# A change to a kernel

A Trainium2 kernel in raw Bass. Each change is traced through the code before it is run; then its result is given, and at the end why.

## The inputs

From the reference program:

~~~python
kernel_name = 'mk_gps_d2_gnn_r16_1d46fa'
~~~

The reference program's inputs, by name, type and shape:

~~~text
x: float32 [3125, 256]
src: int32 [100000]
dst: int32 [100000]
L0_gnn_W_ae: float32 [256, 512]
L0_gnn_b_ae: float32 [512]
L0_gnn_W1: float32 [512, 512]
L0_gnn_b1: float32 [512]
L0_gnn_W2: float32 [512, 256]
L0_gnn_b2: float32 [256]
L0_mix_Wq: float32 [256, 256]
L0_mix_Wkv: float32 [512, 256]
L0_mix_Wproj: float32 [256, 256]
L0_mix_bproj: float32 [256]
L0_ffn_W_gat: float32 [256, 16]
L0_ffn_att_src: float32 [4, 4]
L0_ffn_att_dst: float32 [4, 4]
L0_ffn_b_gat: float32 [16]
L0_ffn_ln_gamma: float32 [16]
L0_ffn_ln_beta: float32 [16]
L0_ffn_W1: float32 [4, 256, 512]
L0_ffn_b1: float32 [4, 512]
L0_ffn_W2: float32 [4, 512, 256]
L0_ffn_b2: float32 [4, 256]
L0_ffn_edge_index: int32 [2, 65536]
L1_gnn_W1: float32 [256, 256]
L1_gnn_W2: float32 [256, 256]
L1_mix_Wqkv: float32 [768, 256]
L1_mix_bqkv: float32 [768]
L1_mix_Wproj: float32 [256, 256]
L1_mix_bproj: float32 [256]
L1_mix_temperature: float32 [1, 8, 1, 1]
L1_ffn_Wr: float32 [256, 8]
L1_ffn_br: float32 [8]
L1_ffn_W1: float32 [8, 256, 256]
L1_ffn_b1: float32 [8, 256]
L1_ffn_g1: float32 [8, 256]
L1_ffn_be1: float32 [8, 256]
L1_ffn_m1: float32 [8, 256]
L1_ffn_v1: float32 [8, 256]
L1_ffn_W2: float32 [8, 256, 256]
L1_ffn_b2: float32 [8, 256]
L1_ffn_g2: float32 [8, 256]
L1_ffn_be2: float32 [8, 256]
L1_ffn_m2: float32 [8, 256]
L1_ffn_v2: float32 [8, 256]
L1_ffn_Wo: float32 [8, 256, 256]
L1_ffn_bo: float32 [8, 256]
~~~

## The kernel

This version passes the check below. Parts that the changes do not touch are left out, as marked.

~~~python
from contextlib import ExitStack, contextmanager
import concourse.bass as bass
from concourse import mybir
ALU = mybir.AluOpType
ACT = mybir.ActivationFunctionType
F32 = mybir.dt.float32
F32R = mybir.dt.float32r
# ... lines 8 to 13 stand in the diff
N = 3125
C = 256
T = 25
P = N // T
G = 5
TG = T // G
NG = TG * P
HALVES = ((0, 313), (313, 312))
HID = 512
E = 100000
CHUNKS = 782
# ... lines 25 to 30 stand in the diff
LN_EPS = 1e-5
ROUND = 12582912.0
WIDE = 128 * T
EXPERTS0 = 4
# ... lines 35 to 37 left out
OWN = N // 125
SLOTS = 128
LISTROWS = ELIST // SLOTS + 125 + 1
LIST2 = LISTROWS * SLOTS
OWNERS = 125
SORT_PER_TILE = 4
SORT_PER_GROUP = 14
KEYS1 = OWN + 1
# ... lines 46 to 48 left out
ACCS = 20
# ... lines 50 to 52 left out
X = DH + 1
def graph_kernel(nc, a, out):
    with ExitStack() as top:
        part_sems = []
        def sem(name):
            part_sems.append(nc.alloc_semaphore(name=name))
            return part_sems[-1]
# ... lines 60 to 67 left out
        ps = top.enter_context(nc.psum_tensor("ps", [128, 8, 512], F32))
        psflat = ps[:].rearrange("p b n -> p (b n)")
        adjacency = dram("adjacency", (T, 128, N))
        ranges_dram = dram("ranges_dram", (OWNERS, 2))
# ... lines 72 to 93 left out
        class Steps:
# ... lines 95 to 110 left out
            def loop(self, count, each):
                before = self.base + self.n
                with self.eng.Fori(0, count) as i:
                    self.base, self.n = i * each + before, 0
                    yield i
                    assert self.n == each, self.n
                self.base, self.n = count * each + before, 0
        def alone(eng, signal, value):
            eng.wait_ge(signal, value)
            eng.sem_inc(waits_met, 1)
# ... lines 121 to 147 left out
        class Places:
            def __init__(self, tag, nkeys, key, scans, places, q):
                self.key, self.scans, self.places = key, scans, places
                self.masks = [q(f"{tag}_mask{i}", [128, EW], I16) for i in range(2)]
# ... lines 152 to 162 left out
            def count(self, step, first, pairs):
                with step.loop(pairs, 2) as pair:
                    for i in range(2):
                        k = ds(pair * 2 + (first + i), 1)
                        step.late(nc.vector.tensor_scalar(self.junk[i][:], self.key[:], iota_k[:, k], None, ALU.is_equal,
# ... lines 168 to 173 left out
            def offsets(self, dve, step, bank, padded=None):
# ... lines 175 to 180 left out
                else:
                    step(nc.vector.tensor_scalar(padded[:], self.cnt[:], SLOTS / 2 - 0.5, 1.0 / SLOTS, ALU.add, ALU.mult))
                    step(nc.vector.tensor_scalar(padded[:], padded[:], ROUND, ROUND, ALU.add, ALU.subtract))
                    step(nc.vector.tensor_scalar(padded[:], padded[:], float(SLOTS), None, ALU.mult))
                step(nc.vector.tensor_tensor_scan(self.first[:], padded[:], padded[:], 0.0, ALU.add, ALU.max))
                step(nc.vector.tensor_tensor(self.first[:], self.first[:], padded[:], ALU.subtract))
                step(nc.vector.tensor_tensor(self.offs[:], ps[:, bank, 0:self.nkeys], self.first[:], ALU.add))
            def place(self, step, k):
                for i in range(2):
                    step.late(nc.vector.tensor_scalar(self.masks[i][:], self.key[:], iota_k[:, ds(k + i, 1)], None,
                                                      ALU.is_equal), 1)
# ... lines 192 to 200 left out
        def scatter_to(pool, start, stop, idx, val, idx_buf, val_buf, dst, limit, staged, scattered):
            def group(g):
# ... lines 203 to 210 left out
            if start == 0:
                group(0)
                start = 1
            with pool.Fori(start, stop) as g:
                alone(pool, scattered, g * 512)
                group(g)
            pool.wait_ge(scattered, stop * 512)
        with ExitStack() as phase:
            def s(name, shape, dt=F32):
# ... lines 220 to 230 stand in the diff
                def q(name, shape, dt=F32):
                    return prep.enter_context(nc.sbuf_tensor(name, shape, dt))
                src_i = q("src_i", [128, CHUNKS_PAD], I32)
                dst_i = q("dst_i", [128, CHUNKS_PAD], I32)
                srcf = q("srcf", [128, CHUNKS_PAD])
                dstf = q("dstf", [128, CHUNKS_PAD])
                src_hi = q("src_hi", [128, CHUNKS_PAD])
                dst_hi = q("dst_hi", [128, CHUNKS_PAD])
                neg_hi = q("neg_hi", [128, CHUNKS_PAD])
                chunk_max = q("chunk_max", [128, CHUNKS_PAD])
                chunk_nmin = q("chunk_nmin", [128, CHUNKS_PAD])
                chunk_iota = q("chunk_iota", [128, CHUNKS_PAD])
                touched = q("touched", [128, CHUNKS_PAD])
                work = q("work", [128, CHUNKS_PAD])
# ... lines 245 to 248 left out
                ranges_f = q("ranges_f", [1, OWNERS, 2])
                runs_sum = q("runs_sum", [1, OWNERS])
                runs_row = q("runs_row", [1, OWNERS])
# ... lines 252 to 273 left out
                def _(sp):
# ... lines 275 to 289 left out
                    sp.dma_start(ranges_dram, rng[0:OWNERS, :]).then_inc(range_out, 16)
# ... lines 291 to 293 left out
                    sp.wait_ge(filled, 48 + 16 * -(-LISTROWS // 128))
                @block.gpsimd
                def _(pool):
                    def iota(out, pattern, base, mult):
# ... lines 298 to 305 stand in the diff
                    nc.gpsimd.memset(tri[:], 1.0).then_inc(made, 1)
                    nc.gpsimd.memset(loop_blocks[:], 0.0).then_inc(made, 1)
                    iota(fill[:], [[0, EW]], DROPPED, 0)
                    iota(fill2[:], [[0, 672]], 31, 0)
                    nc.gpsimd.memset(no_sums[:], 0.0).then_inc(made, 1)
# ... lines 311 to 317 stand in the diff
                    nc.gpsimd.partition_all_reduce(chunk_max[:], dst_hi[:], 128, RMAX).then_inc(reduced, 1)
                    nc.gpsimd.partition_all_reduce(chunk_nmin[:], neg_hi[:], 128, RMAX).then_inc(reduced, 1)
                @block.tensor
                def _(pe):
# ... lines 322 to 324 left out
                def _(dve):
                    step = Steps(dve, dve_step)
                    def quotient(out, in_, d):
                        step(nc.vector.tensor_scalar(out, in_, -(d // 2), 1.0 / d, ALU.add, ALU.mult))
                        step(nc.vector.tensor_scalar(out, out, ROUND, ROUND, ALU.add, ALU.subtract))
                    dve.wait_ge(landed, 64)
                    dve.wait_ge(made, 13)
                    step(nc.vector.memset(own_ident[:], 0.0))
                    for k in range(TG):
                        own_cols = slice(k * OWN, (k + 1) * OWN)
                        step(nc.vector.tensor_copy(own_ident[:, k, own_cols], ident[:, own_cols]))
                    step(nc.vector.tensor_scalar(srcf[:], src_i[:], float(N - 1), None, ALU.min))
                    step(nc.vector.tensor_copy(dstf[:], dst_i[:]))
                    quotient(src_hi[:], srcf[:], P)
                    quotient(dst_hi[:], dstf[:], OWN)
                    step(nc.vector.tensor_scalar(neg_hi[:], dst_hi[:], -1.0, None, ALU.mult))
                    dve.sem_inc(keyed, 1)
                    step(nc.vector.scalar_tensor_tensor(src_low[:], src_hi[:], float(-P), srcf[:], ALU.mult, ALU.add))
                    step(nc.vector.scalar_tensor_tensor(edge_key[:], dstf[:], float(T), src_hi[:], ALU.mult, ALU.add))
                    step(nc.vector.scalar_tensor_tensor(edge_key[:], dst_hi[:], float(4096 - OWN * T), edge_key[:],
                                                        ALU.mult, ALU.add))
                    dve.wait_ge(reduced, 2)
                    step(nc.vector.tensor_scalar(touched[:], chunk_nmin[:], neg_col[:], None, ALU.is_ge))
                    step(nc.vector.scalar_tensor_tensor(touched[:], chunk_max[:], tile_col[:], touched[:],
                                                        ALU.is_ge, ALU.mult))
                    step(nc.vector.scalar_tensor_tensor(work[:], touched[:], -4096.0, chunk_iota[:],
                                                        ALU.mult, ALU.add))
                    step(nc.vector.tensor_reduce(rng[:, 0:1], work[:], AX.X, ALU.min))
                    step(nc.vector.tensor_scalar(rng[:, 0:1], rng[:, 0:1], 4096.0, float(CHUNKS), ALU.add, ALU.min))
                    step(nc.vector.scalar_tensor_tensor(work[:], chunk_iota[:], 1.0, touched[:], ALU.add, ALU.mult))
                    step(nc.vector.tensor_reduce(last[:], work[:], AX.X, ALU.max))
                    step(nc.vector.tensor_tensor(last[:], last[:], rng[:, 0:1], ALU.subtract))
                    step(nc.vector.tensor_scalar(last[:], last[:], 1.0 / RUN, (RUN - 1) / (2.0 * RUN), ALU.mult, ALU.add))
                    step(nc.vector.tensor_scalar(last[:], last[:], ROUND, ROUND, ALU.add, ALU.subtract))
                    step(nc.vector.tensor_scalar(rng[:, 1:2], last[:], 1.0, None, ALU.max))
                    dve.sem_inc(ranged, 1)
                    step(nc.vector.tensor_scalar(esrc[:], esrc_i[:], float(N - 1), None, ALU.min))
                    step(nc.vector.tensor_scalar(edst[:], edst_i[:], float(DROPPED), None, ALU.min))
                    quotient(emajor[:], edst[:], OWN)
                    step(nc.vector.scalar_tensor_tensor(ekey[:], emajor[:], float(-OWN), edst[:], ALU.mult, ALU.add))
                    step(nc.vector.tensor_scalar(emajor[:], edst[:], float(N), 64.0, ALU.is_ge, ALU.mult))
# ... lines 366 to 368 left out
                    sort1.begin(step, float(ELIST + 1))
# ... lines 370 to 377 left out
                    step(nc.vector.tensor_copy(runs_row[:], ranges_f[:, :, 1]))
                    step(nc.vector.tensor_tensor_scan(runs_sum[:], runs_row[:], runs_row[:], 0.0, ALU.add, ALU.max))
                    step(nc.vector.tensor_tensor(ranges_row[:, :, 2], runs_sum[:], runs_row[:], ALU.subtract))
                    step(nc.vector.tensor_copy(ranges_row[:, :, 3], runs_sum[:]))
# ... lines 382 to 390 stand in the diff
                val_buf = q("val_buf1", [128, 32], I32)
                deg_sqrt = q("deg_sqrt", [P, T])
                deg_most = q("deg_most", [128, 1])
                deg_all = q("deg_all", [128, 1])
# ... lines 395 to 402 stand in the diff
                staged = sem("stage1")
                scattered = sem("scatter1")
                parts_summed = sem("degree_summed")
                deg_ready = sem("deg_ready")
                sqrt_ready = sem("sqrt_ready")
                SUM_BANK = (0, 2, 4, 0, 2)
# ... lines 409 to 414 left out
                def ranges_of(engine, group):
                    why = "the ranges were clamped when they were made"
                    _, values = nc.values_load_multi_w_load_instructions(
                        ranges_row[0:1, ds(group, 1), :].rearrange("a g n -> a (g n)"), engines=[engine], min_val=0,
                        max_val=OWNERS * CHUNKS)
                    return (nc.s_assert_within(values[0], 0, CHUNKS, skip_runtime_bounds_check_because=why),
                            nc.s_assert_within(values[1], 1, CHUNKS // RUN + 1, skip_runtime_bounds_check_because=why),
                            values[2],
                            nc.s_assert_within(values[3], 1, OWNERS * CHUNKS, skip_runtime_bounds_check_because=why))
                @block.vector
                def _(dve):
                    nc.vector.memset(counts[:], 0.0).then_inc(prepared, 1)
                    nc.vector.memset(hot_src[:], 1.0).then_inc(prepared, 1)
                    dve.wait_ge(prepared, 2)
                    with dve.Fori(0, T) as tile:
# ... lines 430 to 447 stand in the diff
                    dve.wait_ge(sqrt_ready, 1)
                    nc.vector.reciprocal(dinv[:], deg_sqrt[:])
                    nc.vector.memset(deg_most[:], 0.0).then_inc(most_ready, 1)
                    dve.wait_ge(most_ready, 1)
                    nc.vector.tensor_reduce(deg_most[0:P, :], deg_sqrt[:], AX.X, ALU.max).then_inc(most_ready, 1)
                    dve.wait_ge(most_reduced, 1)
# ... lines 454 to 477 stand in the diff
                def _(act):
                    act.wait_ge(prepared, 2)
# ... lines 480 to 493 stand in the diff
                @block.sync
                def _(sp):
                    with sp.Fori(0, T) as tile:
# ... lines 497 to 503 stand in the diff
                    sp.wait_ge(parts_in, 16)
        class Parts:
            def __init__(self, tag, stack):
# ... lines 507 to 511 left out
            def write(self, step, j, t, rows):
# ... lines 513 to 515 left out
                nc.vector.tensor_tensor(self.lo[:, ds(t, 1), :].rearrange("p t c -> p (t c)"), whole, lead.bitcast(F32),
                                        ALU.subtract)
                return nc.vector.tensor_copy(self.hi[:, ds(t, 1), :].rearrange("p t c -> p (t c)"), lead.bitcast(F32))
        def layer_norm(tag, xnT, u=None, parts=None, spill=False, pool_program=None):
            with ExitStack() as phase, nc.Block() as block:
                def s(name, shape, dt=F32):
                    return phase.enter_context(nc.sbuf_tensor(f"{tag}_{name}", shape, dt))
# ... lines 523 to 539 left out
                def _(dve):
# ... lines 541 to 545 left out
                    step(nc.vector.tensor_tensor(diff[:], stats[:, :, 1], stats[:, :, 4], ALU.subtract))
# ... lines 547 to 796 left out
        class SecondSort:
            def __init__(self, stack):
                def q(name, shape, dt=F32):
                    return stack.enter_context(nc.sbuf_tensor(name, shape, dt))
# ... lines 801 to 818 left out
            def begin(self, dve):
# ... lines 820 to 824 left out
                step(nc.vector.tensor_scalar(self.owner[:], self.dsts[:], -(OWN // 2), 1.0 / OWN, ALU.add, ALU.mult))
                step(nc.vector.tensor_scalar(self.owner[:], self.owner[:], ROUND, ROUND, ALU.add, ALU.subtract))
                step(nc.vector.scalar_tensor_tensor(self.dsts[:], self.owner[:], float(-OWN), self.dsts[:],
# ... lines 828 to 831 left out
                self.places.begin(step, float(LIST2 + 1))
            def turn_columns(self, pe):
                nc.tensor.matmul(ps[0:OWNERS, 7, 0:1], self.padded[0:1, 0:OWNERS], ones[0:1, 0:1], start=True, stop=True)
                nc.tensor.matmul(ps[0:OWNERS, 7, 2:3], self.places.first[0:1, 0:OWNERS], ones[0:1, 0:1], start=True,
                                 stop=True).then_inc(self.columns, 1)
            def finish(self, dve):
# ... lines 838 to 842 left out
                step(nc.vector.tensor_scalar(blocks2[0:OWNERS, :], ps[0:OWNERS, 7, 0:1], 1.0 / SLOTS, None, ALU.mult))
                step(nc.vector.tensor_scalar(start2[0:OWNERS, :], ps[0:OWNERS, 7, 2:3], 1.0 / SLOTS, None, ALU.mult))
# ... lines 845 to 847 left out
                step(nc.vector.tensor_scalar(self.most[:], self.most[:], ROUND, ROUND, ALU.add, ALU.subtract))
# ... lines 849 to 859 left out
        with ExitStack() as layer:
# ... lines 861 to 863 left out
            with ExitStack() as conv:
# ... lines 865 to 871 left out
                with ExitStack() as phase, nc.Block() as block:
                    def s(name, shape, dt=F32):
                        return phase.enter_context(nc.sbuf_tensor(name, shape, dt))
# ... lines 875 to 894 left out
                    def _(pe):
                        pe.wait_ge(landed, 80)
                        sort.turn_columns(pe)
                        with pe.Fori(0, G) as g:
                            piece = 0
                            for first, n in HALVES:
                                for m in range(4):
                                    pe.wait_ge(piece_out, g * 16 + (piece + 1))
                                    o = ps[:, piece % 2, 0:n]
                                    cols = slice(m * 128, (m + 1) * 128)
                                    for c in range(2):
                                        nc.tensor.matmul(o, w_ae[:, c, cols], aggT[:, c, ds(g * NG + first, n)],
                                                         start=(c == 0), stop=False)
                                    nc.tensor.matmul(o, b_ae[0:1, cols], sT[0:1, ds(g * NG + first, n)],
                                                     start=False, stop=True).then_inc(piece_done, 1)
                                    piece += 1
                            for half, (first, n) in enumerate(HALVES):
                                for m in range(4):
                                    pe.wait_ge(piece_out, g * 16 + max(piece + 1, 4 * half + 6))
# ... lines 914 to 926 left out
                    def _(act):
                        act.wait_ge(landed, 80)
                        act.sem_inc(piece_out, 2)
                        with act.Fori(0, G) as g:
                            piece = 0
                            for stage in range(2):
                                for first, n in HALVES:
                                    for m in range(4):
# ... lines 935 to 938 left out
                                        else:
                                            ins = nc.scalar.activation(h1T[:, m, first:first + n],
                                                                       ps[:, piece % 2, 0:n], ACT.Sigmoid,
                                                                       bias=b1[:, m:m + 1])
# ... lines 943 to 963 left out
                with ExitStack() as phase, nc.Block() as block:
# ... lines 965 to 994 left out
                    def _(act):
# ... lines 996 to 999 left out
                        def group(g, last):
# ... lines 1001 to 1010 left out
                        with act.Fori(0, G - 1) as g:
                            group(g, False)
                        group(G - 1, True)
                        act.wait_ge(xn_landed, 16)
            with ExitStack() as mix:
# ... lines 1016 to 1019 left out
                with ExitStack() as phase, nc.Block() as block:
                    def s(name, shape, dt=F32):
                        return phase.enter_context(nc.sbuf_tensor(name, shape, dt))
# ... lines 1023 to 1050 left out
                    def _(pool):
# ... lines 1052 to 1055 left out
                        for h in range(4):
                            w = slice(h * DH, (h + 1) * DH)
# ... lines 1058 to 1138 left out
                with ExitStack() as phase, nc.Block() as block:
                    def s(name, shape, dt=F32):
                        return phase.enter_context(nc.sbuf_tensor(name, shape, dt))
# ... lines 1142 to 1183 left out
                    def _(dve):
# ... lines 1185 to 1188 left out
                        with step.loop(G, 8) as g:
# ... lines 1190 to 1200 left out
                            nc.vector.tensor_tensor(x_g, x_g, bproj[:].unsqueeze(1).to_broadcast([P, TG, C]),
# ... lines 1202 to 1210 left out
        with ExitStack() as layer:
            xnT = layer.enter_context(nc.sbuf_tensor("xnT1", [128, 2, N], F32))
            layer_norm("ln1", xnT, pool_program=lambda pool: second_scatter(pool, 15, 16))
            with ExitStack() as phase, nc.Block() as block:
                def s(name, shape, dt=F32):
                    return phase.enter_context(nc.sbuf_tensor(name, shape, dt))
# ... lines 1217 to 1242 left out
                def _(pe):
                    pe.wait_ge(landed, 48)
                    with pe.Fori(0, G) as g:
                        for half, (first, n) in enumerate(HALVES):
                            pe.wait_ge(piece_out, g * 2 + (half + 1))
                            for c in range(2):
                                last = nc.tensor.matmul(ps[0:16, half, 0:n], w_gat[:, c, :],
# ... lines 1250 to 1257 left out
                def _(act):
                    act.sem_inc(piece_out, 2)
                    with act.Fori(0, G) as g:
                        for half, (first, n) in enumerate(HALVES):
                            act.wait_ge(piece_done, g * 2 + (half + 1))
                            nc.scalar.activation(hT[:, first:first + n], ps[0:16, half, 0:n],
                                                 ACT.Copy).then_inc(piece_out, 1)
                @block.vector
                def _(dve):
# ... lines 1267 to 1276 left out
                    for side in range(2):
                        step(nc.vector.tensor_tensor(prod[:], table[:, :, 0:16],
                                                     att[:, side:side + 1, :].to_broadcast([P, T, 16]), ALU.mult))
# ... lines 1280 to 1282 left out
            with ExitStack() as routed:
                sums_got = routed.enter_context(nc.sbuf_tensor("sums_got", [128, OWN, ACCS], F32))
                with ExitStack() as phase, nc.Block() as block:
                    def s(name, shape, dt=F32):
                        return phase.enter_context(nc.sbuf_tensor(name, shape, dt))
# ... lines 1288 to 1311 left out
                    sums = s("gsums", [128, ACCS, SLOTS + 1])
                    sums_out = s("sums_out", [128, SLOTS, ACCS])
                    upto = s("upto", [128, OWN, SLOTS])
                    terms = s("terms", [128, 16, SLOTS])
                    ends = s("ends", [128, OWN])
                    ends_part = s("ends_part", [128, OWN])
                    own_iota = s("own_iota", [128, OWN])
                    end_i = s("end_i", [128, OWN], I32)
# ... lines 1320 to 1332 left out
                    def look_up(dve, step, n, q):
                        step(nc.vector.tensor_tensor(over[:], block_f[:], blocks2[:], ALU.is_ge))
                        step(nc.vector.tensor_tensor(row_f[:], start2[:], block_f[:], ALU.add))
                        step(nc.vector.scalar_tensor_tensor(row_f[:], over[:], float(2 * LISTROWS), row_f[:],
                                                            ALU.mult, ALU.add))
                        step(nc.vector.tensor_scalar(row_i[:], row_f[:], float(LISTROWS - 1), None, ALU.min))
# ... lines 1339 to 1344 left out
                    def sum_up(dve, step, b, q):
                        step(nc.vector.tensor_tensor(over[:], block_g[:], blocks2[:], ALU.is_ge))
                        step(nc.vector.tensor_tensor(row_out_f[:], start2[:], block_g[:], ALU.add))
                        step(nc.vector.scalar_tensor_tensor(row_out_f[:], over[:], float(2 * LISTROWS), row_out_f[:],
# ... lines 1349 to 1351 left out
                        step(nc.vector.tensor_tensor(same[:], place[:, 1:SLOTS + 1], place[:, 0:SLOTS], ALU.is_equal))
                        step(nc.vector.tensor_scalar(head_bias[:], same[:], -1.0, BIG, ALU.add, ALU.mult))
                        step(nc.vector.tensor_scalar(first_edge[:], same[:], -1.0, 1.0, ALU.mult, ALU.add))
                        step(nc.vector.tensor_tensor(
                            upto[:], place[:, 1:SLOTS + 1].unsqueeze(1).to_broadcast([128, OWN, SLOTS]),
                            own_iota[:].unsqueeze(2).to_broadcast([128, OWN, SLOTS]), ALU.is_le))
                        step(nc.vector.tensor_reduce(ends_part[:], upto[:], AX.X, ALU.add))
# ... lines 1359 to 1373 left out
                        step(nc.vector.tensor_tensor(gap[:], peak[:, :, 0:SLOTS], peak[:, :, 1:SLOTS + 1], ALU.subtract))
                        step(nc.vector.tensor_scalar(gap[:], gap[:], 0.0, None, ALU.min))
                        step(nc.vector.tensor_tensor(leaky[:], leaky[:], peak[:, :, 1:SLOTS + 1], ALU.subtract))
# ... lines 1377 to 1379 left out
                        step(nc.vector.tensor_tensor(decay[:], decay[:], same[:].unsqueeze(1).to_broadcast([128, 4, SLOTS]),
                                                     ALU.mult))
                        for h in range(4):
                            step(nc.vector.tensor_tensor(
                                terms[:, 4 * h:4 * h + 4, :],
                                fetched[:, q, :, 4 * h:4 * h + 4].rearrange("p n e -> p e n"),
                                weight_in[:, h:h + 1, :].to_broadcast([128, 4, SLOTS]), ALU.mult))
                        for n in range(ACCS):
                            h = n // 4 if n < 16 else n - 16
                            term = terms[:, n, :] if n < 16 else weight_in[:, h, :]
                            step(nc.vector.tensor_tensor_scan(sums[:, n, 1:SLOTS + 1], decay[:, h, :], term,
                                                              sums[:, n, 0:1], ALU.mult, ALU.add))
                        step(nc.vector.tensor_copy(sums[:, :, 0:1], sums[:, :, SLOTS:SLOTS + 1]))
                        dve.wait_ge(out_stored, b * 16 + 16)
                        step(nc.vector.tensor_copy(row_out_i[:], row_out_f[:]))
                        step(nc.vector.tensor_copy(sums_out[:], sums[:, :, 1:SLOTS + 1].rearrange("p n s -> p s n")))
                        dve.sem_inc(out_ready, 1)
                    @block.vector
                    def _(dve):
                        step = Steps(dve, dve_step)
                        for buf, v in ((block_f, 0.0), (block_g, 0.0), (place, -1.0), (dst_score, 0.0), (peak, -BIG),
                                       (sums, 0.0), (ends, 0.0), (sums_out, 0.0), (row_out_f, float(2 * LISTROWS))):
# ... lines 1402 to 1411 left out
                        step(nc.vector.scalar_tensor_tensor(ends[:], start2[:].to_broadcast([128, OWN]), float(SLOTS), ends[:],
# ... lines 1413 to 1416 left out
                    def _(pool):
                        nc.gpsimd.iota(own_iota[:], [[1, OWN]], base=0, channel_multiplier=0,
# ... lines 1419 to 1446 left out
                        for d in range(OWN):
# ... lines 1448 to 1450 left out
                        pool.wait_ge(ends_got, 16 * OWN)
# ... lines 1452 to 1491 left out
                    def _(pe):
                        with pe.Fori(0, EXPERTS0 // 2) as pair:
                            for i in range(2):
                                alone(pe, w_landed[i], pair * 48 + 48)
                                with pe.Fori(0, G) as g:
                                    run = pair * (2 * G) + g + i * G
                                    piece = 0
                                    for first, n in HALVES:
                                        for m in range(4):
                                            pe.wait_ge(piece_out, run * 8 + (piece + 1))
# ... lines 1502 to 1508 left out
                                    pe.wait_ge(piece_out, run * 8 + 10)
                                    for j in range(TG):
                                        alone(pe, rows_out, run * TG + (j + 1))
# ... lines 1512 to 1520 left out
                    def _(act):
# ... lines 1522 to 1530 left out
                        with act.Fori(0, EXPERTS0) as e:
                            with act.Fori(0, G) as g:
                                piece = 0
                                for first, n in HALVES:
                                    for m in range(4):
                                        alone(act, piece_done, e * (8 * G) + g * 8 + (piece + 1))
                                        nc.scalar.activation(hT[:, m, first:first + n], ps[:, piece % 2, 0:n], ACT.Gelu,
                                                             bias=b1[:, ds(e, 1), m]).then_inc(piece_out, 1)
# ... lines 1539 to 1549 left out
                with ExitStack() as own, nc.Block() as gates_block:
                    def q(name, shape, dt=F32):
                        return own.enter_context(nc.sbuf_tensor(name, shape, dt))
                    affine = q("gat_affine", [128, 3, 16])
                    den = q("g_den", [128, OWN, 4])
                    rden = q("g_rden", [128, OWN, 4])
                    feat = q("g_feat", [128, OWN, 16])
# ... lines 1557 to 1576 left out
                    def _(sp):
# ... lines 1578 to 1581 left out
                        sp.dma_start(gates_dram.rearrange("(p d) e -> p (d e)", d=OWN),
                                     own_gates[0:N // OWN, :, :].rearrange("p d e -> p (d e)")).then_inc(gates_out, 16)
# ... lines 1584 to 1670 left out
        with ExitStack() as layer:
# ... lines 1672 to 1679 left out
                    def s(name, shape, dt=F32):
                        return phase.enter_context(nc.sbuf_tensor(name, shape, dt))
# ... lines 1682 to 1761 left out
            with ExitStack() as mix:
# ... lines 1763 to 1779 left out
                with ExitStack() as phase, nc.Block() as block:
                    def s(name, shape, dt=F32):
                        return phase.enter_context(nc.sbuf_tensor(name, shape, dt))
# ... lines 1783 to 1908 left out
                    def _(act):
# ... lines 1910 to 1923 left out
                        for two in range(HEADS // 2):
                            to = scores_kv[:, two, 0:8 * X].rearrange("p (h k e) -> p h k e", h=2, k=4)
                            sums = ps[:, two, 0:8 * X].rearrange("p (h k e) -> p h k e", h=2, k=4)
                            nc.scalar.activation(to[:, :, 0, :], sums[:, :, 0, :], ACT.Copy, scale=factors[:, 0:1])
                            nc.scalar.activation(to[:, :, 1:4, :], sums[:, :, 1:4, :], ACT.Copy, scale=1.0 / N)
                            for h in range(2):
                                cols = slice((8 + h) * X, (9 + h) * X)
# ... lines 1931 to 1981 left out
                with ExitStack() as phase, nc.Block() as block:
                    def s(name, shape, dt=F32):
                        return phase.enter_context(nc.sbuf_tensor(name, shape, dt))
# ... lines 1985 to 2013 left out
                    def _(pe):
                        def turn(g, i):
# ... lines 2016 to 2019 left out
                            for k in range(4):
                                chunk = four * 4 + k
# ... lines 2022 to 2060 left out
                    def _(dve):
# ... lines 2062 to 2083 left out
                        def group(g, last):
# ... lines 2085 to 2095 left out
                    def s(name, shape, dt=F32):
                        return phase.enter_context(nc.sbuf_tensor(name, shape, dt))
# ... lines 2098 to 2161 left out
        with ExitStack() as layer:
# ... lines 2163 to 2165 left out
            norm_shift = layer.enter_context(nc.sbuf_tensor("norm_shift", [128, 2, EXPERTS1, 2], F32))
            layer_norm("ln3", xnT)
            with ExitStack() as phase, nc.Block() as block:
                def s(name, shape, dt=F32):
                    return phase.enter_context(nc.sbuf_tensor(name, shape, dt))
# ... lines 2171 to 2198 left out
                def _(pe):
                    pe.wait_ge(landed, 16 * LOADS)
                    with pe.Fori(0, G) as g:
                        for half, (first, n) in enumerate(HALVES):
                            pe.wait_ge(piece_out, g * 2 + (half + 1))
# ... lines 2204 to 2213 left out
                def _(act):
# ... lines 2215 to 2218 left out
                    with act.Fori(0, G) as g:
                        for half, (first, n) in enumerate(HALVES):
                            act.wait_ge(piece_done, g * 2 + (half + 1))
                            nc.scalar.activation(logitT[:, first:first + n], ps[0:EXPERTS1, half, 0:n], ACT.Identity,
                                                 bias=br[:, 0:1]).then_inc(piece_out, 1)
# ... lines 2224 to 2254 left out
            with ExitStack() as phase, nc.Block() as block:
                def s(name, shape, dt=F32):
                    return phase.enter_context(nc.sbuf_tensor(name, shape, dt))
# ... lines 2258 to 2286 left out
                def _(pe):
                    pe.sem_inc(w_used, 2)
                    with pe.Fori(0, EXPERTS1 // 2) as pair:
                        for i in range(2):
                            alone(pe, w_landed[i], pair * 48 + 48)
                            with pe.Fori(0, G) as g:
                                run = pair * (2 * G) + g + i * G
                                piece = 0
                                for stage in range(2):
                                    for half, (first, n) in enumerate(HALVES):
                                        for m in range(2):
                                            need = piece + 1 if stage == 0 else max(piece + 1, 2 * half + 4)
                                            pe.wait_ge(piece_out, run * 8 + need)
# ... lines 2300 to 2307 left out
                                for j in range(TG):
                                    pe.wait_ge(piece_out, run * 8 + (8 if (j + 1) * P <= HALVES[0][1] else 10))
                                    pe.wait_ge(rows_out, run * TG + (j + 1))
# ... lines 2311 to 2318 left out
                def _(act):
                    act.sem_inc(piece_out, 2)
                    with act.Fori(0, EXPERTS1) as e:
                        with act.Fori(0, G) as g:
                            piece = 0
                            for stage, hT in enumerate((h1T, h2T)):
                                for first, n in HALVES:
                                    for m in range(2):
                                        alone(act, piece_done, e * (8 * G) + g * 8 + (piece + 1))
                                        nc.scalar.activation(hT[:, m, first:first + n], ps[:, piece % 2, 0:n], ACT.Relu,
                                                             scale=norm_scale[:, stage, ds(e, 1), m],
                                                             bias=norm_shift[:, stage, ds(e, 1), m]).then_inc(piece_out, 1)
# ... lines 2331 to 2379 left out
    return run(nc, [feeds], core_ids=[0]).results[0]["out_0"]
~~~

## The check

Each version is built for the chip and then run in the instruction-level simulator with its race detector on. The run must end, and the outputs must be finite and agree with the reference within bounds. A version can fail by a data race, a semaphore race, a deadlock, NaN or inf, wrong values, a read of memory that it has not written, or a refusal by the build. The simulator fills memory that was never written with NaN and refuses most reads of bytes that still belong to an earlier tile. The race detector takes semaphore waits and drains, with what follows from them, as order. Queue order serves between TensorE's matmuls and transposes, except in the row-tile case below; on another engine it does not order a compute instruction's write after an earlier compute instruction's read, whatever the distance. It also counts as data races, when nothing orders them, two engines on one PSUM bank and 32-partition quadrant, reads included; two matmuls from different row tiles of one tiling mode into one bank and quadrant; and two Pool instructions in which different Q7 cores both read or both write the same 16 partitions, the cores being counted from each operand's start partition. A wait on an engine's compute instruction covers its earlier compute instructions. Most reads of SBUF or PSUM bytes last written under another tensor's name are refused, padding included.

## Change 1, to the kernel above

~~~diff
--- before.py
+++ after.py
@@ -8,6 +8,7 @@
 BF16 = mybir.dt.bfloat16
 I32 = mybir.dt.int32
 I16 = mybir.dt.int16
+F16 = mybir.dt.float16
 AX = mybir.AxisListType
 RMAX = bass.bass_isa.ReduceOp.max
 ds = bass.ds
@@ -25,6 +26,7 @@
 RUN = 4
 CHUNKS_PAD = CHUNKS + RUN
 GW = T * 25
+GH = (GW + 1) // 2
 HEADS = 8
 DH = C // HEADS
 LEAD = -4096
@@ -220,11 +222,11 @@
                 return phase.enter_context(nc.sbuf_tensor(name, shape, dt))
             pos1 = s("pos1", [128, EW], I32)
             val1 = s("val1", [128, EW], I32)
-            neg_group = s("neg_group", [128, OWNERS])
-            col_iota = s("col_iota", [128, GW], I16)
+            neg_group = s("neg_group", [128, OWNERS + 2])
+            col_iota = s("col_iota", [128, 2 * GH, RUN], F16)
             own_ident = s("own_ident", [128, TG, P + 1], BF16)
-            loop_blocks = s("loop_blocks", [128, T - 1 + TG * GW], BF16)
-            src_low = s("src_low", [128, CHUNKS_PAD])
+            loop_blocks = s("loop_blocks", [128, T + TG * GW], BF16)
+            src_low = s("src_low", [128, CHUNKS_PAD], F16)
             edge_key = s("edge_key", [128, CHUNKS_PAD])
             ranges_row = s("ranges_row", [1, OWNERS, 4], I32)
             with ExitStack() as prep, nc.Block() as block:
@@ -298,8 +300,8 @@
                         nc.gpsimd.iota(out, pattern, base=base, channel_multiplier=mult,
                                        allow_small_or_imprecise_dtypes=True).then_inc(made, 1)
                     iota(iota_k[:], [[1, KEYS2]], 0, 0)
-                    iota(neg_group[:], [[-4096, OWNERS]], 0, 0)
-                    iota(col_iota[:], [[1, GW]], 0, 0)
+                    iota(neg_group[:], [[-4096, OWNERS + 2]], 0, 0)
+                    iota(col_iota[:], [[1, 2 * GH], [0, RUN]], 0, 0)
                     iota(chunk_iota[:], [[1, CHUNKS_PAD]], 0, 0)
                     iota(tile_col[:], [[0, 1]], 0, 1)
                     iota(neg_col[:], [[0, 1]], 0, -1)
@@ -311,7 +313,7 @@
                     pool.wait_ge(made, 11)
                     nc.gpsimd.affine_select(out=tri[:], in_=tri[:], compare_op=ALU.is_gt, fill=0.0, base=0,
                                             pattern=[[1, 128]], channel_multiplier=-1).then_inc(made, 1)
-                    eye = loop_blocks[:, T - 1:].rearrange("p (d s) -> p d s", s=T)[:, :, 0]
+                    eye = loop_blocks[:, T - 1:T - 1 + TG * GW].rearrange("p (d s) -> p d s", s=T)[:, :, 0]
                     nc.gpsimd.affine_select(out=eye, in_=eye, compare_op=ALU.not_equal, fill=1.0, base=0,
                                             pattern=[[-1, P]], channel_multiplier=1).then_inc(made, 1)
                     pool.wait_ge(keyed, 1)
@@ -382,9 +384,10 @@
             with ExitStack() as build, nc.Block() as block:
                 def q(name, shape, dt=F32):
                     return build.enter_context(nc.sbuf_tensor(name, shape, dt))
-                hot_src = q("hot_src", [128, RUN, P + 1], BF16)
-                hot_key = q("hot_key", [128, RUN, GW], BF16)
-                counts = q("counts", [128, TG, GW])
+                hot_src = q("hot_src", [128, P + 1, RUN], BF16)
+                hot_key = [q(f"hot_key{half}", [128, GH, RUN], BF16) for half in range(2)]
+                key_in = q("key_in", [128, TG, CHUNKS_PAD], F16)
+                counts = q("counts", [128, TG, 2, GH])
                 degree_part = q("degree_part", [T, N])
                 degree_row = q("degree_row", [T, P])
                 idx_buf = q("idx_buf1", [128, 32], I32)
@@ -395,8 +398,10 @@
                 most_ready = sem("deg_most_ready")
                 most_reduced = sem("deg_most_reduced")
                 prepared = sem("counts_zeroed")
-                hot_ready = sem("hot_ready")
-                hot_used = sem("hot_used")
+                key_ready = sem("key_ready")
+                src_ready = sem("hot_src_ready")
+                half_ready = [sem(f"hot_key_ready{half}") for half in range(2)]
+                half_used = [sem(f"hot_key_used{half}") for half in range(2)]
                 group_out = sem("group_out")
                 stored = [sem(f"adj_stored{k}") for k in range(TG)]
                 parts_in = sem("degree_parts")
@@ -430,18 +435,22 @@
                         for k in range(TG):
                             group = tile * TG + k
                             first, runs, before, _ = ranges_of(mybir.EngineType.DVE, group)
+                            alone(dve, key_ready, group + 1)
                             with dve.Fori(0, runs) as i:
-                                for j in range(RUN):
-                                    chunk = nc.s_assert_within(
-                                        first + i * RUN + j, 0, CHUNKS_PAD - 1, skip_runtime_bounds_check_because=(
-                                            "a group's runs end with its last chunk, or a run after the first"))
-                                    n = before + i
-                                    dve.wait_ge(hot_used, n * RUN + (j + 1))
-                                    nc.vector.tensor_scalar(hot_src[:, j, 0:P], col_iota[:, 0:P],
-                                                            src_low[:, ds(chunk, 1)], None, ALU.is_equal)
-                                    nc.vector.tensor_scalar(hot_key[:, j, :], col_iota[:], edge_key[:, ds(chunk, 1)],
-                                                            neg_group[:, ds(group, 1)], ALU.subtract,
-                                                            ALU.is_equal).then_inc(hot_ready, 1)
+                                n = before + i
+                                chunk = nc.s_assert_within(
+                                    first + i * RUN, 0, CHUNKS_PAD - RUN, skip_runtime_bounds_check_because=(
+                                        "a group's runs end with its last chunk, or a run after the first"))
+                                def match(out, cols, keys):
+                                    return nc.vector.tensor_tensor(
+                                        out, col_iota[:, cols, :],
+                                        keys.unsqueeze(1).to_broadcast([128, cols.stop - cols.start, RUN]), ALU.is_equal)
+                                keys = key_in[:, k, ds(chunk, RUN)]
+                                alone(dve, half_used[0], n + 1)
+                                match(hot_key[0][:], slice(0, GH), keys).then_inc(half_ready[0], 1)
+                                alone(dve, half_used[1], n + 1)
+                                match(hot_src[:, 0:P, :], slice(0, P), src_low[:, ds(chunk, RUN)]).then_inc(src_ready, 1)
+                                match(hot_key[1][:], slice(GH, 2 * GH), keys).then_inc(half_ready[1], 1)
                     dve.wait_ge(parts_in, 16)
                     nc.vector.tensor_reduce(degree_row[:], degree_part[:].rearrange("t (d s) -> t d s", s=T), AX.X,
                                             ALU.add).then_inc(parts_summed, 1)
@@ -454,24 +463,27 @@
                     nc.vector.tensor_scalar(many_edges[:], deg_all[0:1, :], 60.0, None, ALU.is_gt)
                 @block.tensor
                 def _(pe):
-                    pe.sem_inc(hot_used, RUN)
+                    for half in range(2):
+                        pe.sem_inc(half_used[half], 1)
                     with pe.Fori(0, T) as tile:
                         for k in range(TG):
                             group = tile * TG + k
                             _, runs, before, _ = ranges_of(mybir.EngineType.PE, group)
-                            sums = psflat[0:P + 1, SUM_BANK[k] * 512:SUM_BANK[k] * 512 + GW]
+                            sums = [ps[0:P + 1, SUM_BANK[k] + half, 0:GH] for half in range(2)]
                             pe.wait_ge(group_out, group + (TG + 1 - SUM_BACK[k]))
-                            for b, e in ((0, 512), (512, GW)):
-                                nc.tensor.matmul(sums[:, b:e], own_ident[0:P, k, :],
-                                                 loop_blocks[0:P, ds(tile * -1 + (T - 1 + k * GW + b), e - b)],
+                            for half in range(2):
+                                nc.tensor.matmul(sums[half], own_ident[0:P, k, :],
+                                                 loop_blocks[0:P, ds(tile * -1 + (T - 1 + k * GW + half * GH), GH)],
                                                  start=True, stop=True, skip_group_check=True)
                             with pe.Fori(0, runs) as i:
-                                for j in range(RUN):
-                                    pe.wait_ge(hot_ready, (before + i) * RUN + (j + 1))
-                                    for b, e in ((0, 512), (512, GW)):
-                                        last = nc.tensor.matmul(sums[:, b:e], hot_src[:, j, :], hot_key[:, j, b:e],
+                                n = before + i
+                                pe.wait_ge(src_ready, n + 1)
+                                for half in range(2):
+                                    pe.wait_ge(half_ready[half], n + 1)
+                                    for j in range(RUN):
+                                        last = nc.tensor.matmul(sums[half], hot_src[:, :, j], hot_key[half][:, :, j],
                                                                 start=False, stop=True, skip_group_check=True)
-                                    last.then_inc(hot_used, 1)
+                                    last.then_inc(half_used[half], 1)
                     pe.wait_ge(parts_summed, 1)
                     nc.tensor.transpose(ps[0:P, 7, 0:T], degree_row[:], ident[0:T, 0:T]).then_inc(deg_ready, 1)
                 @block.scalar
@@ -480,14 +492,20 @@
                     act.sem_inc(group_out, TG)
                     for k in range(TG):
                         act.sem_inc(stored[k], 16)
+                    def key_of(group, k):
+                        nc.scalar.activation(key_in[:, k, :], edge_key[:], ACT.Identity,
+                                             bias=neg_group[:, ds(group, 1)]).then_inc(key_ready, 1)
+                    key_of(0, 0)
+                    key_of(1, 1)
                     with act.Fori(0, T) as tile:
                         for k in range(TG):
                             group = tile * TG + k
+                            key_of(group + 2, (k + 2) % TG)
                             _, _, _, upto = ranges_of(mybir.EngineType.Activation, group)
                             act.wait_ge(stored[k], tile * 16 + 16)
-                            alone(act, hot_used, upto * RUN + RUN)
-                            nc.scalar.activation(counts[0:P + 1, k, :],
-                                                 psflat[0:P + 1, SUM_BANK[k] * 512:SUM_BANK[k] * 512 + GW],
+                            alone(act, half_used[0], upto + 1)
+                            alone(act, half_used[1], upto + 1)
+                            nc.scalar.activation(counts[0:P + 1, k, :, :], ps[0:P + 1, SUM_BANK[k]:SUM_BANK[k] + 2, 0:GH],
                                                  ACT.Copy).then_inc(group_out, 1)
                     act.wait_ge(deg_ready, 1)
                     nc.scalar.activation(deg_sqrt[:], ps[0:P, 7, 0:T], ACT.Sqrt, bias=ones[0:P, 0:1]).then_inc(sqrt_ready, 1)
@@ -497,7 +515,7 @@
                         for k in range(TG):
                             alone(sp, group_out, tile * TG + (k + TG + 1))
                             sp.dma_start(adjacency[ds(tile, 1), :, k * GW:(k + 1) * GW].rearrange("a p n -> (a p) n"),
-                                         counts[:, k, :]).then_inc(stored[k], 16)
+                                         counts[:, k, :, :].rearrange("p h c -> p (h c)")[:, 0:GW]).then_inc(stored[k], 16)
                     for k in range(TG):
                         sp.wait_ge(stored[k], T * 16 + 16)
                     sp.dma_start(degree_part[:], adjacency[:, P, :]).then_inc(parts_in, 16)
~~~

### Trace

1. The diff, hunk by hunk.
- `F16` and `GH = (GW + 1) // 2` are added: GW = 625, GH = 313.
- `neg_group` grows to 127 columns, `col_iota` becomes [128, 626, 4] fp16, `loop_blocks` gains one column (3150), `src_low` becomes fp16.
- The two iotas follow the new shapes; `eye` is cut to `T - 1:T - 1 + TG * GW`.
- `hot_src` becomes [128, 126, 4]; `hot_key` splits into two [128, 313, 4] tiles; `key_in` [128, 5, 786] fp16 is new; `counts` is [128, 5, 2, 313].
- `hot_ready` and `hot_used` give way to `key_ready`, `src_ready`, `half_ready[0..1]`, `half_used[0..1]`.
- VectorE: three `tensor_tensor` matches per run of 4 chunks.
- TensorE: sums in banks `SUM_BANK[k] + half`, 313 columns each.
- ScalarE: `key_of` writes `key_in` two groups ahead; the copy waits on both `half_used`.
- SP: the store takes the first 625 of 626 columns.

2. Values. `edge_key = dst*25 + src_hi + dst_hi*(4096 - 625)`, which is `4096*dst_hi + 25*(dst - 25*dst_hi) + src_hi`. Adding `neg_group[group] = -4096*group` gives 0..624 for edges of the group, integers that fp16 holds exactly (up to 2048). For other groups the value is at least 4096 or at most 624 - 4096 = -3472, and rounding keeps it far from 0..625. `col_iota` 0..625 and `src_low` 0..124 are exact too, so matching is unchanged.

3. Range of `key_in`. Does the fp16 output overflow? For group 0, an edge with dst_hi = 16 gives 65536 or more, above the fp16 maximum of 65504, and for real edges dst_hi runs to 124 (about 508,000). `key_of` converts all 786 columns, so most entries of every `key_in` slot are out of range. The Trainium skill does not say whether that conversion saturates or gives inf. `is_equal` against inf gives 0, so no output becomes non-finite through it. The check as stated asks for finite outputs; an inf inside `key_in` is a possible stop, not a shown one.

4. Bounds. `key_of(group + 2, ...)` at the last group, 124, reads column 126 of 127. The `loop_blocks` slice starts at 24 - tile + 625k + 313*half. At tile 0, k = 4, half 1 it is 2837 and ends at 3150, the new width; `memset(loop_blocks[:], 0.0)` writes all of it. At tile 24, k = 0 it starts at 0. The extra column 625 is dropped by `[:, 0:GW]` in the store. `eye` again spans 3125 columns, 125 steps of 25. Each matmul output is 313 fp32, within one bank. `hot_src[:, P, :]` keeps the 1.0 of `memset(hot_src[:], 1.0)`, since matches write only `0:P`.

5. Counts on `half_used`. Each starts at 1 and gains 1 per run. VectorE at run n waits `half_used[0] >= n + 1`: run n - 1's half-0 matmuls are complete before `hot_key[0]` is overwritten. `hot_src` is written after `half_used[1] >= n + 1`, which comes from the last matmul of run n - 1 and covers the half-0 reads too. At n = 0 both waits are met by the initial increments. TensorE at run n waits `src_ready >= n + 1`, then each `half_ready`. VectorE issues all three matches of run n needing only run n - 1, so no cycle forms. `src_ready` cannot reach n + 2 before TensorE passes its wait, because the next match needs `half_used[1] >= n + 2`. ScalarE waits `upto + 1`, with `upto = before + runs`: the group's last run is complete in both banks.

6. PSUM banks. The pairs (0,1), (2,3), (4,5), (0,1), (2,3) are those the old `psflat` slice of 625 columns covered. `pe.wait_ge(group_out, group + (TG + 1 - SUM_BACK[k]))` holds the `start=True` matmuls until an earlier copy is done; `SUM_BACK` is left out, so its values are not checked. Each half's first matmul clears only its own bank, by the zero-region rule of the Trainium skill, "PSUM — Partial Sum Buffer".

7. `key_in`, write then read. ScalarE increments `key_ready` for keys 0, 1, then key g + 2 in trip g, so key g brings it to g + 1. `alone(dve, key_ready, group + 1)` matches. Key g goes to slot g % 5, since `(k + 2) % TG` equals (g + 2) % 5, and VectorE reads `key_in[:, k, ...]`. `edge_key` and `neg_group` come from the earlier block. `key_ready` runs ahead of its waiter, with increments from one engine only.

8. `key_in`, write after read on VectorE. In trip g ScalarE overwrites slot (g + 2) % 5, last holding key g - 3. First case: g = 3 overwrites slot 0. ScalarE has by then waited `half_used[1] >= upto + 1` for group 2. That follows TensorE's wait on `half_ready[1]` for group 2's last run, which is later on VectorE than every read of key 0. The chain closes it, and likewise at g = 124.

9. `key_in`, write after write on ScalarE. `key_of(5, 0)` in trip 3 rewrites what `key_of(0, 0)` wrote. Order: `key_of(0, 0)` increments `key_ready`, VectorE waits on it, then `half_ready`, `half_used`, ScalarE's wait. At the tail, keys 125 and 126 overwrite keys 120 and 121, both consumed. Ordered through semaphores, not the queue.

10. Neighbours on ScalarE. `key_of` touches SBUF only, and the copy touches `counts` and PSUM; they share no bytes. `act.wait_ge(stored[k], tile * 16 + 16)` still guards `counts[:, k]`. In trip g, ScalarE issues key g + 2 before blocking, so VectorE's wait for group g + 1 was served in trip g - 1 and nothing deadlocks.

11. Operand legality. The matches take two SBUF inputs from partition 0, fp16 in, bf16 out, one with a zero step on the middle dimension, as other `to_broadcast` operands printed here. `chunk` ranges to 782, and 782 + 4 = 786 fits. An odd `chunk` is 2-byte aligned, which the Trainium skill, "SBUF — State Buffer", gives as the legal alignment. The matmul operands step 4 elements: stationary [128, 126], moving [128, 313], both bf16, with all steps inside the partition row. The bias is an fp32 [128, 1] pointer at a register offset. An fp16 iota carries `allow_small_or_imprecise_dtypes=True`. Space grows by about 10 KiB; the total cannot be formed.

12. Weighing. Every semaphore count agrees and no unordered access was found. The riskiest new access is the overwrite of `key_in` in `key_of(group + 2, (k + 2) % TG)`, closed by the previous trip's `alone(act, half_used[1], upto + 1)`. The remaining possible fault is the fp16 overflow of step 3, which would stop the run only if intermediate inf is refused; after it comes a refusal of a new operand form. The printed lines carry no inf to an output, so the forecast is a pass, with real doubt from step 3.

Verdict before the run: it passes the check (chance of passing: 57 in 100).

### Result

The version produced NaN or inf.

~~~text
NonfiniteError: key_in has 30048 nonfinite elements, 18.75%
~~~

## Why change 1 failed

Another version passed the same check. Against the failing version:

~~~diff
--- before.py
+++ after.py
@@ -27,6 +27,7 @@
 CHUNKS_PAD = CHUNKS + RUN
 GW = T * 25
 GH = (GW + 1) // 2
+GROUP_STEP = 640
 HEADS = 8
 DH = C // HEADS
 LEAD = -4096
@@ -224,6 +225,7 @@
             val1 = s("val1", [128, EW], I32)
             neg_group = s("neg_group", [128, OWNERS + 2])
             col_iota = s("col_iota", [128, 2 * GH, RUN], F16)
+            half_iota = s("half_iota", [128, 2 * GH, RUN], F16)
             own_ident = s("own_ident", [128, TG, P + 1], BF16)
             loop_blocks = s("loop_blocks", [128, T + TG * GW], BF16)
             src_low = s("src_low", [128, CHUNKS_PAD], F16)
@@ -300,7 +302,7 @@
                         nc.gpsimd.iota(out, pattern, base=base, channel_multiplier=mult,
                                        allow_small_or_imprecise_dtypes=True).then_inc(made, 1)
                     iota(iota_k[:], [[1, KEYS2]], 0, 0)
-                    iota(neg_group[:], [[-4096, OWNERS + 2]], 0, 0)
+                    iota(neg_group[:], [[-GROUP_STEP // 2, OWNERS + 2]], 0, 0)
                     iota(col_iota[:], [[1, 2 * GH], [0, RUN]], 0, 0)
                     iota(chunk_iota[:], [[1, CHUNKS_PAD]], 0, 0)
                     iota(tile_col[:], [[0, 1]], 0, 1)
@@ -343,8 +345,10 @@
                     dve.sem_inc(keyed, 1)
                     step(nc.vector.scalar_tensor_tensor(src_low[:], src_hi[:], float(-P), srcf[:], ALU.mult, ALU.add))
                     step(nc.vector.scalar_tensor_tensor(edge_key[:], dstf[:], float(T), src_hi[:], ALU.mult, ALU.add))
-                    step(nc.vector.scalar_tensor_tensor(edge_key[:], dst_hi[:], float(4096 - OWN * T), edge_key[:],
+                    step(nc.vector.scalar_tensor_tensor(edge_key[:], dst_hi[:], float(GROUP_STEP - OWN * T), edge_key[:],
                                                         ALU.mult, ALU.add))
+                    step(nc.vector.tensor_scalar(edge_key[:], edge_key[:], 0.5, None, ALU.mult))
+                    step(nc.vector.tensor_scalar(half_iota[:], col_iota[:], 0.5, None, ALU.mult))
                     dve.wait_ge(reduced, 2)
                     step(nc.vector.tensor_scalar(touched[:], chunk_nmin[:], neg_col[:], None, ALU.is_ge))
                     step(nc.vector.scalar_tensor_tensor(touched[:], chunk_max[:], tile_col[:], touched[:],
@@ -441,16 +445,16 @@
                                 chunk = nc.s_assert_within(
                                     first + i * RUN, 0, CHUNKS_PAD - RUN, skip_runtime_bounds_check_because=(
                                         "a group's runs end with its last chunk, or a run after the first"))
-                                def match(out, cols, keys):
+                                def match(out, iota, cols, keys):
                                     return nc.vector.tensor_tensor(
-                                        out, col_iota[:, cols, :],
+                                        out, iota[:, cols, :],
                                         keys.unsqueeze(1).to_broadcast([128, cols.stop - cols.start, RUN]), ALU.is_equal)
                                 keys = key_in[:, k, ds(chunk, RUN)]
                                 alone(dve, half_used[0], n + 1)
-                                match(hot_key[0][:], slice(0, GH), keys).then_inc(half_ready[0], 1)
+                                match(hot_key[0][:], half_iota, slice(0, GH), keys).then_inc(half_ready[0], 1)
                                 alone(dve, half_used[1], n + 1)
-                                match(hot_src[:, 0:P, :], slice(0, P), src_low[:, ds(chunk, RUN)]).then_inc(src_ready, 1)
-                                match(hot_key[1][:], slice(GH, 2 * GH), keys).then_inc(half_ready[1], 1)
+                                match(hot_src[:, 0:P, :], col_iota, slice(0, P), src_low[:, ds(chunk, RUN)]).then_inc(src_ready, 1)
+                                match(hot_key[1][:], half_iota, slice(GH, 2 * GH), keys).then_inc(half_ready[1], 1)
                     dve.wait_ge(parts_in, 16)
                     nc.vector.tensor_reduce(degree_row[:], degree_part[:].rearrange("t (d s) -> t d s", s=T), AX.X,
                                             ALU.add).then_inc(parts_summed, 1)
~~~

`key_of` writes `edge_key + neg_group[group]` into the fp16 tile `key_in`. That sum is `4096*(dst_hi - group)` plus 0..624. For group 0, `dst_hi = 16` gives 65536, above the fp16 maximum of 65504, and for real edges `dst_hi` runs to 124. The output overflows. The rule comes from the message: the simulator stops on nonfinite elements in the intermediate `key_in`, before any output is compared. The count implies a view of 30048 / 0.1875 = 160256 elements, which is not one slot (128 × 786 = 100608). It is 128 × 313 × 4, the broadcast view of `keys` in a `match` that writes a `hot_key` half, so the count fits VectorE's read of `key_in` and not ScalarE's write. 30048 / 313 = 96 of the 512 keys of one run are nonfinite. The message does not name the group; 96 is also 782 × 128 − 100000, the padding of the last chunk, whose contents are not printed. The earlier kernel subtracted inside a `tensor_scalar` on the fp32 `edge_key` and never stored the difference in fp16.

The repair sets the group step to `GROUP_STEP = 640` and halves `edge_key` and `neg_group` (step 320); the keys are compared with `half_iota`, half of `col_iota`. For real edges the largest key becomes (124 × 640 + 624) / 2 = 39992; the most negative is -126 × 320 = -40320. Half-integers up to 312.5 are exact, and neighbouring groups give at least 320 or at most -8. This removes the overflow itself.

Chip harm is unsettled (not run): neither inf nor a saturated value would equal 0..625 arithmetically.

The trace in hindsight. Step 3 found the overflow: "an edge with dst_hi = 16 gives 65536 or more, above the fp16 maximum of 65504". It then discounted it as "a possible stop, not a shown one", reading only the sentence on finite outputs. The check also lists "NaN or inf" among the ways a version fails, without limiting it to outputs, which covers `key_in`. The overflow depends on no schedule and arises in the first `key_of(0, 0)`, so step 12 should have ranked it first instead of naming the `key_in` overwrite as the riskiest access. Its "only if intermediate inf is refused" was left untested against that wording.

Step 2's "matching is unchanged" leaned on rounding and ignored range. Step 11's "Space grows by about 10 KiB" stands: `key_in` adds 7860 bytes and `col_iota` 3758, less 1572 for `src_low`, plus about 40, which is near 10 KiB. The orderings of steps 5 to 10 and the operand forms remain in the passing version.

To carry over. When a change stores an fp32 key or index in fp16, compute the largest magnitude over all elements written, not only those meant to match. An overflow to inf stops this check when a comparison reads the overflowed elements of the intermediate tile, even when the comparison would discard the value.
